# A change to a kernel

A Trainium2 kernel in raw Bass. Each change is traced through the code before it is run; then its result is given, and at the end why.

## The inputs

The reference program's inputs, by name, type and shape:

~~~text
L0_attn_hidden_states: float32 [8, 512, 128]
L0_attn_Wq: float32 [128, 128]
L0_attn_Wk: float32 [128, 128]
L0_attn_Wv: float32 [128, 128]
L0_attn_Wg: float32 [128, 128]
L0_attn_Wo: float32 [128, 128]
L0_attn_lepe_w: float32 [128, 1, 5]
L0_attn_lepe_b: float32 [128]
L0_ffn_shared_gate: float32 [256, 128]
L0_ffn_shared_up: float32 [256, 128]
L0_ffn_shared_down: float32 [128, 256]
L0_ffn_gate_w: float32 [8, 128, 256]
L0_ffn_up_w: float32 [8, 128, 256]
L0_ffn_down_w: float32 [8, 256, 128]
L0_ffn_router_w: float32 [8, 128]
L0_ffn_routing_bias: float32 [8]
~~~

## The kernel

This version passes the check below. Parts that the changes do not touch are left out, as marked.

~~~python
from contextlib import ExitStack
import numpy as np
import concourse.bass as bass
from concourse import mybir
P = 128
ALU = mybir.AluOpType
ACT = mybir.ActivationFunctionType
AX = mybir.AxisListType
F32 = mybir.dt.float32
F32R = mybir.dt.float32r
BF16 = mybir.dt.bfloat16
I32 = mybir.dt.int32
B, S, D = 8, 512, 128
T = S // P
NH, DK = 8, 16
E = 8
I = 256
HALVES = I // P
GU = 2 * I
EW = 2 * GU + I
TAPS = 5
PAD = TAPS // 2
VW = D + 2
EPS = 1e-5
# ... lines 25 to 31 stand in the diff
NG = {l: len(GROUPS[l]) for l in (1, 3)}
XT, XB, HB, YB, GB = 4, 6, 4, 3, 2
YG = 3
def blocks(l, g):
    first, end = GROUPS[l][g]
    return 2 * T * (end - first) + E - 1
def pairs(l, g):
    return (blocks(l, g) + 1) // 2
def group_of(l, b):
    return next(g for g, (first, end) in enumerate(GROUPS[l]) if first <= b < end)
class Plan:
    def __init__(self):
        self.units, self.stage, self.load_at = [], {}, {}
        self.special, self.ready, self.pool = [], {}, 0.0
        st = self.stage
        for b, t in enumerate(STARTS):
            st["ln", 1, b], st["root", 1, b], st["shift", 1, b], st["norm", 1, b] = t, t + 0.2, t + 0.4, t + 0.5
            st["turn", 1, b], st["hi", 1, b], st["lo", 1, b] = t + 0.8, t + 1.0, t + 1.2
            self.router(1, b, t + 1.3)
            self.special += [(t + 2, ("S", 1, b, 0)), (t + 2.1, ("S", 1, b, 1))]
        todo = [(l, g) for l in (1, 3) for g in range(NG[l])]
        while todo or self.special:
            k = len(self.units)
            self.special.sort()
            if self.special and self.special[0][0] <= k:
                u = self.special.pop(0)[1]
                self.units.append(u)
                if u[0] == "A":
                    self.attention(u[1], u[2], k)
                continue
            group = todo[0] if todo else None
            if group in self.ready and k >= self.ready[group] + 1.5:
                l, g = group
                done = sum(1 for u in self.units if u and u[:3] == ("R", l, g))
                self.units.append(("R", l, g, done))
                self.load_at[l, g, done] = max(k - 4, self.ready[group] + 0.1)
                if done + 1 == pairs(l, g):
                    todo.pop(0)
                    self.gather(l, g, k + 3.4)
                    if l == 1:
                        for b in range(*GROUPS[1][g]):
                            self.before_attention(b, st["combine", 1, b] + 0.6)
                continue
            self.units.append(None)
    def router(self, l, b, t):
        st = self.stage
        st["logits", l, b], st["bias", l, b] = t, t + 0.2
        g = group_of(l, b)
        if b + 1 == GROUPS[l][g][1]:
            st["clamp", l, g], st["sigmoid", l, g] = t + 0.3, t + 0.4
            st["probs", l, g], st["rank", l, g] = t + 0.6, t + 0.9
            self.scatter(l, g, t + 1.3)
# ... lines 84 to 97 stand in the diff
                self.pool += PER_DMA
            st["combine", l, b] = self.pool + 0.8
            st["store", b] = self.pool + 1.5
    def norm(self, l, b, t):
        st = self.stage
        st["ln", l, b], st["root", l, b], st["shift", l, b], st["norm", l, b] = t, t + 0.6, t + 1.0, t + 1.1
        st["turn", l, b], st["hi", l, b], st["lo", l, b] = t + 1.5, t + 1.7, t + 1.9
    def before_attention(self, b, t):
        self.norm(2, b, t)
        self.special.append((t + 2.2, ("A", b, "KV")))
    def attention(self, b, which, k):
        st = self.stage
        if which == "KV":
            st["k_tok", b], st["v_tok", b], st["rope", b] = k + 0.6, k + 0.8, k + 1.1
            self.special.append((k + 1, ("A", b, "Q")))
        elif which == "Q":
            st["q_cos", b], st["q_sin", b], st["q_add", b] = k + 0.8, k + 1.1, k + 2.1
            self.special.append((k + 1, ("A", b, "VG")))
        else:
            for name, at in (("vT", 0.8), ("og", 0.9), ("conv0", 1.1), ("tap1", 1.4), ("tap2", 1.8), ("tap3", 2.2),
                             ("tap4", 2.6), ("kv", 1.8), ("mask", 2.1), ("den", 2.4), ("invert", 2.6),
                             ("rden_turn", 2.8), ("rdenT", 3.0), ("num", 2.9), ("spread", 3.2), ("rden_bc", 3.4),
                             ("attend", 3.8), ("gate", 4.0), ("out", 4.5), ("add", 4.8)):
                st[name, b] = k + at
            self.norm(3, b, k + 4.9)
            self.router(3, b, k + 7.0)
            self.special += [(k + 8, ("S", 3, b, 0)), (k + 8.1, ("S", 3, b, 1))]
    def tenth(self, name, *key):
        return int(round(10 * self.stage[(name, *key)]))
def build(nc, x, wq, wqp, wk, wv, wg, wo, lepe_w, lepe_b, sgate, sup, sdown, gate_w, up_w, down_w,
          router, rbias, cos_f, sin_f, cos_t, sin_t, blockmask, headmask, expand, tri, ident_in, earlier,
          block_rows, rising, out):
    plan = Plan()
    units = plan.units
    slot_of = {u: k for k, u in enumerate(units) if u}
    routed = [u for u in units if u and u[0] == "R"]
    nth_routed = {u: n for n, u in enumerate(routed)}
    hidden_units = [u for u in units if u and u[0] in "RS"]
    nth_hidden = {u: n for n, u in enumerate(hidden_units)}
    shared = [u[1:3] for u in units if u and u[0] == "S" and u[3] == 1]
    nth_shared = {lb: n for n, lb in enumerate(shared)}
    nth_unit = {u: n for n, u in enumerate([u for u in units if u])}
    turns = sorted([(l, b) for l in (1, 2, 3) for b in range(B)], key=lambda lb: plan.stage[("turn", *lb)])
    xt_of = {lb: n % XT for n, lb in enumerate(turns)}
    first_slot = int(np.floor(min(plan.stage.values())))
    end_slot = int(np.ceil(max(plan.stage.values()))) + 3
    def last_reader(l, b):
        return ("A", b, "VG") if l == 2 else ("S", l, b, 1)
    with ExitStack() as ctx:
        def sb(name, shape, dt=F32):
            return ctx.enter_context(nc.sbuf_tensor(name, shape, dt))
        def ps(name, shape=(P, 512)):
            return ctx.enter_context(nc.psum_tensor(name, list(shape), F32))
        def sem(name):
            return ctx.enter_context(nc.semaphore(name))
# ... lines 153 to 164 left out
        QQ, KV, VG = slice(0, 2 * D), slice(2 * D, 4 * D), slice(3 * D, 5 * D)
# ... lines 166 to 208 left out
        hT = [sb(f"hT{i}", [P, 512]) for i in range(2)]
        ys = [sb(f"ys{i}", [P, 2, D]) for i in range(YB)]
        yg = [sb(f"yg{i}", [P, 2, T, D]) for i in range(YG)]
        k_rot = sb("k_rot", [P, T, D])
        v_tok = sb("v_tok", [P, T, VW])
        vT = [sb(f"vT{i}", [P, S + 2 * PAD]) for i in range(2)]
        vsum = [sb(f"vsum{i}", [P, 1]) for i in range(2)]
        ogate = [sb(f"ogate{i}", [P, S]) for i in range(2)]
        kv_bd, ks_bd = sb("kv_bd", [P, D]), sb("ks_bd", [P, NH])
        den, rden = sb("den", [P, T * NH]), sb("rden", [P, T * NH])
        rdenT = sb("rdenT", [T * NH, P])
        conv, att, oT, k_tok, ks_, qc, qs, q_rot, rden_bc = [raw[:, n] for n in range(9)]
        k_tok, ks_ = [ap.rearrange("p (t d) -> p t d", t=T) for ap in (k_tok, ks_)]
        room = [max(2 * pairs(l, g) for l in (1, 3) if g < NG[l]) * P for g in range(max(NG.values()))]
        sorted_rows = [nc.dram_tensor(f"x_sorted{g}", [n, D], F32).ap() for g, n in enumerate(room)]
        x_sorted = {(l, g): sorted_rows[g][0:2 * pairs(l, g) * P] for l, g in groups}
        y_sorted = {lg: nc.dram_tensor("y_sorted%d_%d" % lg, [2 * pairs(*lg) * P, D], F32).ap() for lg in groups}
        x_loaded = [sem(f"x_loaded{b}") for b in range(B)]
        shared_loaded, router_loaded, ident_loaded = sem("shared_loaded"), sem("router_loaded"), sem("ident_loaded")
        w_loaded = [sem(f"w_loaded{n}") for n in range(E // 2)]
        attn_loaded, const_loaded = sem("attn_loaded"), sem("const_loaded")
        zero_set, blanked = sem("zero_set"), [sem(f"blanked{g}") for g in range(len(room))]
        router_hi_done, router_lo_done = sem("router_hi_done"), sem("router_lo_done")
        shared_hi_done, shared_lo_done = sem("shared_hi_done"), sem("shared_lo_done")
# ... lines 233 to 239 stand in the diff
        hT_ready, hT_done, y_ready, y_copied = sem("hT_ready"), sem("hT_done"), sem("y_ready"), sem("y_copied")
        shared_ready, updated = sem("shared_ready"), [sem(f"updated{b}") for b in range(B)]
        ln_link = {l: sem(f"ln_link{l}") for l in (1, 2, 3)}
        rstd_done = {l: sem(f"rstd_done{l}") for l in (1, 2, 3)}
        shift_done = {l: sem(f"shift_done{l}") for l in (1, 2, 3)}
        xn_done = {l: sem(f"xn_done{l}") for l in (1, 2, 3)}
        xnT_ready = {l: sem(f"xnT_ready{l}") for l in (1, 2, 3)}
        xt_hi_done = {l: sem(f"xt_hi_done{l}") for l in (1, 2, 3)}
        xt_lo_done = {l: sem(f"xt_lo_done{l}") for l in (1, 2, 3)}
        logits_ready = {l: sem(f"logits_ready{l}") for l in (1, 3)}
        bias_link = {l: sem(f"bias_link{l}") for l in (1, 3)}
        logits_read = {l: sem(f"logits_read{l}") for l in (1, 3)}
        clamped = {l: sem(f"clamped{l}") for l in (1, 3)}
        sig_done = {l: sem(f"sig_done{l}") for l in (1, 3)}
        route_link = {l: sem(f"route_link{l}") for l in (1, 3)}
        chosen_done = {l: sem(f"chosen_done{l}") for l in (1, 3)}
        weigh_link = {l: sem(f"weigh_link{l}") for l in (1, 3)}
        counts_ready = {l: sem(f"counts_ready{l}") for l in (1, 3)}
        counts_read = {l: sem(f"counts_read{l}") for l in (1, 3)}
        place_link = {l: sem(f"place_link{l}") for l in (1, 3)}
        places_done = {l: sem(f"places_done{l}") for l in (1, 3)}
        offsets_done = {l: sem(f"offsets_done{l}") for l in (1, 3)}
        scattered = {lg: sem("scattered%d_%d" % lg) for lg in groups}
# ... lines 263 to 270 left out
        o_sum_done, oT_done, proj_ready = sem("o_sum_done"), sem("oT_done"), sem("proj_ready")
        stored = sem("stored")
        def wait(eng, s, value):
            if value > 0:
                eng.wait_ge(s, value)
        def update(l, b, step):
            early = plan.tenth("combine", l, b) < 10 * (slot_of["S", l, b, 1] + 2) + 2
            order = (("first", "second", "shared") if early else ("shared", "first", "second"))
            if step == "attention":
                return 4
            return (0 if l == 1 else 4) + order.index(step) + 1
        def freed(k):
            u = units[k]
            if u is None:
                return None
            if u[0] == "R":
                return (y_copied, nth_routed[u] + 1), (h_done, nth_hidden[u] + 1)
            if u[0] == "S":
                return (h_done, nth_hidden[u] + 1), (h_done, nth_hidden[u] + 1)
            b = u[1]
            return {"Q": ((q_cos_done, b + 1), (q_sin_done, b + 1)), "VG": ((vT_done, b + 1), (og_done, b + 1)),
                    "KV": ((v_tok_done, b + 1), (v_tok_done, b + 1))}[u[2]]
        def place(*items):
            at = {}
# ... lines 295 to 300 stand in the diff
            for tenth in range(10 * first_slot, 10 * end_slot):
                if tenth % 10 in fixed:
                    fixed[tenth % 10](tenth // 10)
                for piece in at.get(tenth, ()):
                    piece()
        block = ctx.enter_context(nc.Block())
        aw_raw, router_raw = raw_attn[:, 0:NA * D], raw_attn[:, NA * D:]
        @block.sync
        def _(sp):
            def load_x(b):
                sp.dma_start(X[:, b], x[b].rearrange("(t p) d -> p t d", p=P)).then_inc(x_loaded[b], 16)
            def load_pair(u):
                def piece():
                    _, l, g, n = u
                    r = nth_routed[u]
                    if n == 0:
                        sp.wait_ge(scattered[l, g], 16 * 2 * tiles[l, g])
                    wait(sp, xbt_ready, r - XB + 1)
                    sp.dma_start(xb[r % XB][:], x_sorted[l, g][2 * n * P:2 * (n + 1) * P].rearrange("(j p) d -> p j d", p=P)
                                 ).then_inc(xb_loaded[r % XB], 16)
                return piece
            def store_pair(k):
                u = unit_at(k - 2)
                if not u or u[0] != "R":
                    return
                _, l, g, n = u
# ... lines 327 to 368 left out
            for o, src in enumerate((wq, wqp, wk, wv, wg)):
# ... lines 370 to 377 left out
            items = [(int(round(10 * plan.load_at[u[1:]])), load_pair(u)) for u in routed]
            items += [(plan.tenth("store", b), store_out(b)) for b in range(B)]
            run(place(*items), {3: store_pair})
            sp.wait_ge(stored, 16 * B)
        @block.tensor
        def _(pe):
            held = {}
            def take(bank, done, value):
                if bank in held:
                    pe.wait_ge(*held[bank])
                held[bank] = (done, value)
# ... lines 389 to 393 left out
            def find_experts(k):
# ... lines 395 to 397 left out
                _, l, g, n = u
# ... lines 399 to 402 left out
                _, expert[nth_routed[u]] = nc.values_load_multi_w_load_instructions(
                    offsets[l, g][0:1, 2 * n:2 * n + 2], engines=[mybir.EngineType.PE], min_val=0, max_val=(E - 1) * EW)
            def pair_turn(k):
# ... lines 406 to 408 left out
                _, l, g, n = u
                r = nth_routed[u]
                pe.wait_ge(xb_loaded[r % XB], 16 * (r // XB + 1))
                wait(pe, xbt_lo_done, r)
                for j in range(2):
                    mm = pe.transpose(xt_ps[:, j * P:(j + 1) * P], xb[r % XB][:, j], ident[:])
                mm.then_inc(xbt_ready, 1)
            def front(k, j):
# ... lines 417 to 419 left out
                before = next((freed(i) for i in range(k - 2, -1, -2) if units[i]), None)
                bank = gu[k % 2]
                if before:
                    pe.wait_ge(*before[j])
                if u[0] == "R":
# ... lines 425 to 428 left out
                    lo = w_flat[:, bass.ds(v + GU, GU)].bitcast(F32R)
                    pe.matmul(bank[:, j], xbt_hi[r % 2][:, at], hi, start=True, stop=False)
                    pe.matmul(bank[:, j], xbt_lo[r % 2][:, at], hi, start=False, stop=False)
                    mm = pe.matmul(bank[:, j], xbt_hi[r % 2][:, at], lo, start=False, stop=True)
                elif u[0] == "S":
                    _, l, b, half = u
                    pe.wait_ge(xt_lo_done[l], b + 1)
                    if l == 1 and b == 0:
                        pe.wait_ge(shared_lo_done, 1)
                    at = slice(j * I + half * P, j * I + half * P + P)
                    mm = product3(bank[:, j], sw_hi[:, at], sw_lo[:, at], xt_hi[xt_of[l, b]][:], xt_lo[xt_of[l, b]][:],
                                  True, True)
                else:
                    _, b, which = u
                    pe.wait_ge(xt_lo_done[2], b + 1)
                    if b == 0:
                        pe.wait_ge(attn_lo_done, 1)
                    m_hi, m_lo = xt_hi[xt_of[2, b]], xt_lo[xt_of[2, b]]
                    if which == "KV":
                        for t in (2 * j, 2 * j + 1):
                            at = slice(t * P, (t + 1) * P)
                            mm = product3(bank[:, j, (t % 2) * 2 * D:(t % 2 + 1) * 2 * D], m_hi[:, at], m_lo[:, at],
                                          aw_hi[:, KV], aw_lo[:, KV], True, True)
                    else:
# ... lines 453 to 460 stand in the diff
                    return
                pe.wait_ge(h_done, nth_hidden[u] + 1)
                take("ht", hT_done, nth_routed[u] + 1)
                for q in range(4):
                    mm = pe.transpose(ht_ps[:, q * P:(q + 1) * P], hs[nth_hidden[u] % HB][:, q * P:(q + 1) * P], ident[:])
                mm.then_inc(hT_ready, 1)
            def down(k):
                u = unit_at(k - 2)
                if not u or u[0] == "A" or (u[0] == "S" and u[3] == 0):
                    return
                if u[0] == "R":
                    r = nth_routed[u]
                    pe.wait_ge(hT_done, r + 1)
                    bank = gu[k % 2][:, 0]
                    for j in range(2):
                        for half in range(HALVES):
                            at = (2 * j + half) * P
                            mm = pe.matmul(bank[:, j * D:(j + 1) * D], hT[r % 2][:, at:at + P],
                                           w_flat[:, bass.ds(expert[r][j] + 2 * GU + half * D, D)],
                                           start=half == 0, stop=half == 1)
                    mm.then_inc(y_ready, 1)
                else:
                    _, l, b, _ = u
                    n = nth_hidden[u]
                    pe.wait_ge(h_done, n + 1)
                    take("ht", updated[b], update(l, b, "shared"))
                    for t in range(T):
                        for half in range(HALVES):
                            m = nth_hidden["S", l, b, half]
                            mm = pe.matmul(ht_ps[:, t * D:(t + 1) * D], hs[m % HB][:, t * P:(t + 1) * P],
                                           swd[:, half * D:(half + 1) * D], start=half == 0, stop=half == 1)
                    mm.then_inc(shared_ready, 1)
            def xn_turn(l, b):
                def piece():
                    pe.wait_ge(xn_done[l], b + 1)
                    take("m1", xt_lo_done[l], b + 1)
                    for t in range(T):
                        mm = pe.transpose(m1[:, t * P:(t + 1) * P], xn[:, b, t], ident[:])
                    mm.then_inc(xnT_ready[l], 1)
                return piece
            def logits(l, b):
                def piece():
                    pe.wait_ge(xt_lo_done[l], b + 1)
                    take("m0", logits_read[l], b + 1)
                    hi, lo = xt_hi[xt_of[l, b]], xt_lo[xt_of[l, b]]
                    for t in range(T):
# ... lines 507 to 509 left out
                        mm = pe.matmul(m0[:, 2 * t * E:(2 * t + 1) * E], lo[:, at], router_cut[:, 0], start=False, stop=True)
                    mm.then_inc(logits_ready[l], 1)
                return piece
            def count(l, g):
                def piece():
# ... lines 515 to 521 left out
                    for t in range(n):
                        mm = pe.matmul(m0[:, (t + 1) * E:(n + 1) * E].rearrange("p (t e) -> p t e", e=E), ones_bf[:],
                                       c[:, t:t + 1, :].to_broadcast([P, n - t, E]), start=False, stop=t == n - 1)
                    mm.then_inc(counts_ready[l], 1)
                return piece
            def kv(b):
                def piece():
# ... lines 529 to 531 left out
                    for t in range(T):
                        mm = pe.matmul(m0[:, 0:VW], k_rot[:, t, :], v_tok[:, t, :], start=t == 0, stop=t == T - 1)
                    mm.then_inc(kv_ready, 1)
                return piece
            def denominators(b):
                def piece():
# ... lines 538 to 540 left out
                    for t in range(T):
                        mm = pe.matmul(m1[:, t * NH:(t + 1) * NH], q_rot[:, t * P:(t + 1) * P], ks_bd[:],
                                       start=True, stop=True)
                    mm.then_inc(den_ready, 1)
                return piece
            def rden_turn(b):
# ... lines 547 to 551 left out
            def spread(b):
                def piece():
                    pe.wait_ge(rdenT_done, b + 1)
                    take("m1", rbc_done, b + 1)
                    for t in range(T):
                        mm = pe.matmul(m1[:, t * P:(t + 1) * P], expd[:, t, :], rdenT[:], start=True, stop=True)
                    mm.then_inc(rbc_ready, 1)
# ... lines 559 to 566 left out
            def out_project(b):
                def piece():
                    pe.wait_ge(oT_done, b + 1)
                    take("m0", updated[b], 4)
                    for t in range(T):
                        mm = pe.matmul(m0[:, t * D:(t + 1) * D], oT[:, t * P:(t + 1) * P], wo_sb[:],
                                       start=True, stop=True)
                    mm.then_inc(proj_ready, 1)
# ... lines 575 to 578 left out
            items = [(plan.tenth("turn", l, b), xn_turn(l, b)) for l, b in turns]
            items += [(plan.tenth("logits", l, b), logits(l, b)) for l in (1, 3) for b in range(B)]
            items += [(plan.tenth("count", l, g), count(l, g)) for l, g in groups]
            for name, make in (("kv", kv), ("den", denominators), ("rden_turn", rden_turn), ("num", numerators),
                               ("spread", spread), ("out", out_project)):
                items += [(plan.tenth(name, b), make(b)) for b in range(B)]
            run(place(*items), {0: down, 3: lambda k: front(k, 1), 5: hidden_turn, 6: pair_turn, 7: lambda k: front(k, 0),
                                8: find_experts})
        @block.scalar
        def _(act):
            def copy(dst, src, ready, value, done, *free):
                def piece():
                    act.wait_ge(ready, value)
                    for s, n in free:
                        wait(act, s, n)
                    nc.scalar.activation(dst, src, ACT.Copy).then_inc(done, 1)
                return piece
            def y_copy(k):
# ... lines 597 to 601 left out
                wait(act, y_stored[r % YB], 16 * (r // YB))
                nc.scalar.activation(ys[r % YB][:].rearrange("p j d -> p (j d)"), gu[k % 2][:, 0, 0:2 * D],
                                     ACT.Copy).then_inc(y_copied, 1)
            def pair_hi(k):
# ... lines 606 to 610 left out
                if r >= 2:
                    act.wait_ge(gu_ready, nth_unit[routed[r - 2]] + 1)
                nc.scalar.activation(xbt_hi[r % 2][:], xt_ps[:, 0:2 * P], ACT.Copy).then_inc(xbt_hi_done, 1)
            def silu(k):
                u = unit_at(k)
                if not u or u[0] == "A":
                    return
                n = nth_hidden[u]
                act.wait_ge(gu_ready, nth_unit[u] + 1)
                wait(act, h_done, n - GB + 1)
# ... lines 621 to 624 left out
                nc.scalar.activation(dst, src, ACT.Silu).then_inc(silu_done, 1)
            def hT_copy(k):
# ... lines 627 to 631 left out
                wait(act, y_ready, r - 1)
                nc.scalar.activation(hT[r % 2][:], ht_ps[:], ACT.Copy).then_inc(hT_done, 1)
            def round_xn(l, b):
                n = turns.index((l, b))
                free = ()
                if n >= XT:
                    free = ((gu_ready, nth_unit[last_reader(*turns[n - XT])] + 1),)
                return copy(xt_hi[xt_of[l, b]][:], m1[:], xnT_ready[l], b + 1, xt_hi_done[l], *free)
            def normalize(l, b):
                def piece():
# ... lines 642 to 647 left out
                    for t in range(T):
                        ins = nc.scalar.activation(xn[:, b, t], X[:, b, t], ACT.Identity, bias=shifts[:, l, b % 2, t:t + 1],
# ... lines 650 to 659 left out
            def tokens(b, which):
                u = ("A", b, "KV")
                src = gu[slot_of[u] % 2][:].rearrange("p j (t w d) -> p (j t) w d", t=2, w=2)
                if which == 0:
                    return copy(k_tok, src[:, :, 0], gu_ready, nth_unit[u] + 1, k_copied, (k_link, 2 * b),
                                (w_lo_done, E))
                return copy(v_tok[:, :, 0:D], src[:, :, 1], gu_ready, nth_unit[u] + 1, v_tok_done, (kv_ready, b), (pads_set, 1))
            def values_T(b):
                def piece():
                    u = ("A", b, "VG")
                    act.wait_ge(gu_ready, nth_unit[u] + 1)
                    wait(act, conv_link, 4 * (b - 1))
                    wait(act, att_done, b - 1)
# ... lines 673 to 676 left out
            def out_gate(b):
                u = ("A", b, "VG")
                return copy(ogate[b % 2][:], gu[slot_of[u] % 2][:, 1], gu_ready, nth_unit[u] + 1, og_done, (oT_done, b - 1))
            def first_tap(b):
                def piece():
                    act.wait_ge(vT_done, b + 1)
                    wait(act, o_sum_done, b)
                    if b == 0:
                        act.wait_ge(const_loaded, 160)
                    nc.scalar.activation(conv, vT[b % 2][:, 0:S], ACT.Identity, bias=tap_bias[:, 0:1],
# ... lines 687 to 699 left out
            items = [(1 + 3 * e, cut_weights(e)) for e in range(E)]
            items += [(130, copy(aw_hi[:], aw_raw, attn_loaded, 80, attn_hi_done))]
            items += [(plan.tenth("norm", l, b), normalize(l, b)) for l, b in turns]
            items += [(plan.tenth("hi", l, b), round_xn(l, b)) for l, b in turns]
            items += [(plan.tenth("sigmoid", l, g), sigmoids(l, g)) for l, g in groups]
            for b in range(B):
                items += [(plan.tenth("k_tok", b), tokens(b, 0)), (plan.tenth("v_tok", b), tokens(b, 1)),
                          (plan.tenth("vT", b), values_T(b)), (plan.tenth("og", b), out_gate(b)),
                          (plan.tenth("conv0", b), first_tap(b)),
                          (plan.tenth("rdenT", b), copy(rdenT[:], m0[0:T * NH, 0:P], rdenT_ready, b + 1, rdenT_done, (rbc_ready, b))),
                          (plan.tenth("rden_bc", b), copy(rden_bc, m1[:], rbc_ready, b + 1, rbc_done, (att_done, b), (shared_lo_done, 1)))]
            run(place(*items), {2: y_copy, 6: hT_copy, 7: pair_hi, 9: silu})
        @block.gpsimd
        def _(pool):
# ... lines 714 to 717 left out
                return ap[:].rearrange("p t (o d) -> p t o d", o=1)[:, :, :, a:b].to_broadcast([P, T, NH, b - a])
            def rope(b):
                def cos_part():
                    pool.wait_ge(k_copied, b + 1)
                    wait(pool, kv_ready, b)
                    nc.gpsimd.tensor_tensor(heads(k_rot[:], 0, DK), heads(k_tok, 0, DK), table(cost, 0, DK), ALU.mult)
                def sin_part():
                    nc.gpsimd.tensor_tensor(heads(ks_, 0, half), heads(k_tok, half, DK), table(sint, 0, half),
                                            ALU.mult).then_inc(k_link, 1)
                    nc.gpsimd.tensor_tensor(heads(ks_, half, DK), heads(k_tok, 0, half), table(sint, half, DK),
                                            ALU.mult).then_inc(k_link, 1)
                def add_parts():
                    pool.wait_ge(k_link, 2 * b + 2)
                    nc.gpsimd.tensor_tensor(k_rot[:], k_rot[:], ks_, ALU.add).then_inc(k_rot_done, 1)
                return cos_part, sin_part, add_parts
            def add_q(b):
                def piece():
                    pool.wait_ge(q_cos_done, b + 1)
                    pool.wait_ge(q_sin_done, b + 1)
                    wait(pool, num_ready, b)
                    nc.gpsimd.tensor_tensor(q_rot, qc, qs, ALU.add).then_inc(q_rot_done, 1)
                return piece
            def root(l, b):
                def piece():
# ... lines 742 to 749 stand in the diff
                    pool.wait_ge(xn_done[l], b + 1)
                    pool.wait_ge(places_done[l], g + 1)
                    if n == 0 and l == 1:
                        pool.wait_ge(blanked[g], 16 * -(-room[g] // (2 * T * D)))
                    if n == 0 and l == 3 and g < NG[1]:
                        pool.wait_ge(xbt_ready, nth_routed["R", 1, g, pairs(1, g) - 1] + 1)
                    nc.gpsimd.indirect_dma_start(
                        x_sorted[l, g], bass.IndirectOffsetOnAxis(places[l, g][:, k, t:t + 1], 0),
                        xn[:, b, t % T], None).then_inc(scattered[l, g], 16)
                return piece
            def gather(l, b, n):
                def piece():
                    g = group_of(l, b)
                    first = GROUPS[l][g][0]
                    k, t = n // T, n % T
                    slot = b % YG
                    if n == 0:
                        r = nth_routed["R", l, g, pairs(l, g) - 1]
                        for i in range(YB):
                            pool.wait_ge(y_stored[i], 16 * ((r - i) // YB + 1))
                        old = (l, b - YG) if b >= YG else ((1, max(c for c in range(B) if c % YG == slot)) if l == 3 else None)
# ... lines 771 to 776 stand in the diff
                return piece
            nc.gpsimd.memset(yg[1][:], 0.0).then_inc(zero_set, 1)
            nc.gpsimd.memset(minus_half[:], -0.5).then_inc(half_set, 1)
            nc.gpsimd.memset(ones_bf[:], 1.0).then_inc(ones_set, 1)
            nc.gpsimd.memset(vT[0][:], 0.0)
            nc.gpsimd.memset(vT[1][:], 0.0)
            nc.gpsimd.memset(v_tok[:], 1.0).then_inc(pads_set, 1)
            pool.wait_ge(half_set, 1)
            def cut_weights(e):
                def piece():
                    pool.wait_ge(w_hi_done, e + 1)
                    nc.gpsimd.tensor_tensor(w[:, e, GU:2 * GU].bitcast(F32R), raw[:, e], w[:, e, 0:GU],
                                            ALU.subtract).then_inc(w_lo_done, 1)
                return piece
            items = [(2 + 3 * e, cut_weights(e)) for e in range(E)]
            items += [(plan.tenth("root", l, b), root(l, b)) for l, b in turns]
            for l, g in groups:
                items += [(plan.tenth("scatter", l, g, n), scatter(l, g, n)) for n in range(2 * tiles[l, g])]
            for b in range(B):
                items += [(plan.tenth("gather", l, b, n), gather(l, b, n)) for l in (1, 3) for n in range(2 * T)]
                items += [(plan.tenth("rope", b), rope(b)), (plan.tenth("q_add", b), add_q(b))]
            run(place(*items), {})
        @block.vector
        def _(dve):
# ... lines 801 to 813 left out
            def pair_lo(k):
# ... lines 815 to 819 left out
                if r >= 2:
                    dve.wait_ge(gu_ready, nth_unit[routed[r - 2]] + 1)
                v.tensor_tensor(xbt_lo[r % 2][:], xt_ps[:, 0:2 * P], xbt_hi[r % 2][:].bitcast(F32),
                                ALU.subtract).then_inc(xbt_lo_done, 1)
            def hidden(k):
                u = unit_at(k)
                if not u or u[0] == "A":
                    return
                n = nth_hidden[u]
                dve.wait_ge(silu_done, n + 1)
# ... lines 830 to 835 left out
                if u[0] == "R":
                    v.tensor_tensor(hs[n % HB][:].rearrange("p (j i) -> p j i", j=2),
                                    gs[n % GB][:].rearrange("p (j i) -> p j i", j=2), gu[k % 2][:, :, I:GU],
                                    ALU.mult).then_inc(h_done, 1)
                else:
                    v.tensor_tensor(hs[n % HB][:], gs[n % GB][:], gu[k % 2][:, 1], ALU.mult).then_inc(h_done, 1)
            def flat(ap):
                return ap.rearrange("p t d -> p (t d)")
            def add_shared(k):
# ... lines 845 to 847 left out
                _, l, b, _ = u
                dve.wait_ge(shared_ready, nth_shared[l, b] + 1)
                wait(dve, updated[b], update(l, b, "shared") - 1)
                v.scalar_tensor_tensor(out=flat(X[:, b]), in0=ht_ps[:], scalar=0.5, in1=flat(X[:, b]),
                                       op0=ALU.mult, op1=ALU.add).then_inc(updated[b], 1)
            def combine(l, b):
                def part(k, step):
                    def piece():
# ... lines 856 to 858 left out
                        wait(dve, updated[b], update(l, b, step) - 1)
                        at = (b - GROUPS[l][group_of(l, b)][0]) * T
                        for t in range(T):
                            ins = v.scalar_tensor_tensor(out=X[:, b, t], in0=yg[b % YG][:, k, t],
                                                         scalar=wsel[l, group_of(l, b)][:, k, at + t:at + t + 1], in1=X[:, b, t],
                                                         op0=ALU.mult, op1=ALU.add)
# ... lines 865 to 867 left out
            def ln(l, b):
# ... lines 869 to 882 left out
                moments = (link(partial), link(aggregate),
                           link(lambda: v.tensor_scalar(ve[:, l, b % 2], m[:, :, 1], EPS, None, ALU.add)))
# ... lines 885 to 889 left out
            def cut_xn(l, b):
                def piece():
# ... lines 892 to 894 left out
                    if n >= XT:
                        dve.wait_ge(gu_ready, nth_unit[last_reader(*turns[n - XT])] + 1)
                    v.tensor_tensor(xt_lo[i][:], m1[:], xt_hi[i][:].bitcast(F32), ALU.subtract).then_inc(xt_lo_done[l], 1)
                return piece
            def biased(l, b):
                def piece():
# ... lines 901 to 905 left out
                    v.tensor_tensor(rows, halves[:, :, 0],
                                    rbias_sb[:].rearrange("p (o e) -> p o e", o=1).to_broadcast([P, T, E]),
                                    ALU.add).then_inc(bias_link[l], 1)
                    dve.wait_ge(bias_link[l], b + 1)
                    v.tensor_tensor(rows, rows, halves[:, :, 1], ALU.add).then_inc(logits_read[l], 1)
                return piece
            def route(l, g):
                link = chain(route_link[l], g * ROUTE_LINKS)
                n, end = tiles[l, g], GROUPS[l][g][1]
                p, oh, top = pr[:, 0:n], onehot[l, g][:], m_top[:, :, 0:n]
                def spread(ap):
                    return ap.rearrange("p (t o) -> p t o", o=1).to_broadcast([P, n, E])
                first_wins = rising_sb[:].rearrange("p (o e) -> p o e", o=1).to_broadcast([P, n, E])
                def clamp():
                    dve.wait_ge(logits_read[l], end)
# ... lines 921 to 925 left out
                def branches():
                    dve.wait_ge(sig_done[l], g + 1)
                    v.tensor_tensor(pt[:, 0, 0:n], pt[:, 0, 0:n], pt[:, 2, 0:n], ALU.mult)
                    return v.tensor_scalar(pt[:, 1, 0:n], pt[:, 1, 0:n], 0.5, 0.5, ALU.mult, ALU.add)
# ... lines 930 to 934 left out
                def best(k, src):
                    return (link(lambda: v.tensor_reduce(top[:, k], src, AX.X, ALU.max)),
                            link(lambda: v.tensor_tensor(found[:, 0:n], src, spread(top[:, k]), ALU.is_equal)),
                            link(lambda: v.tensor_tensor(found[:, 0:n], found[:, 0:n], first_wins, ALU.mult)),
                            link(lambda: v.tensor_reduce(lead[:, 0:n], found[:, 0:n], AX.X, ALU.max)),
                            link(lambda: v.tensor_tensor(oh[:, k], first_wins, spread(lead[:, 0:n]), ALU.is_equal)))
                probs = (link(inverse), link(branches), link(branch_of),
                         link(lambda: v.tensor_tensor(p, pt[:, 0, 0:n], pt[:, 1, 0:n], ALU.add)))
                ranks = (*best(0, p),
                         link(lambda: v.scalar_tensor_tensor(out=rest[:, 0:n], in0=oh[:, 0], scalar=-4.0, in1=p,
                                                             op0=ALU.mult, op1=ALU.add)),
                         *best(1, rest[:, 0:n]))
                assert len(link.made) == ROUTE_LINKS
                def choose():
                    dve.wait_ge(route_link[l], (g + 1) * ROUTE_LINKS)
                    v.memset(chosen[l, g][:, n], 0.0)
                    v.tensor_tensor(chosen[l, g][:, 0:n], oh[:, 0], oh[:, 1], ALU.add).then_inc(chosen_done[l], 1)
                wlink = chain(weigh_link[l], g * 3)
                weights = (wlink(lambda: v.tensor_tensor(psum2[:, 0:n], top[:, 0], top[:, 1], ALU.add)),
# ... lines 954 to 959 left out
            def positions(l, g):
                n, nb = tiles[l, g], 2 * pairs(l, g)
                link = chain(place_link[l], g * PLACE_LINKS)
                count = m0[:, 0:(n + 1) * E].rearrange("p (t e) -> p t e", e=E)
                earlier_experts = tri_sb[:]
                def up_to_block():
                    dve.wait_ge(counts_ready[l], g + 1)
                    return v.tensor_scalar(padded[:], count[:, n], float(P - 1), None, ALU.add)
                def based():
                    dve.wait_ge(place_link[l], g * PLACE_LINKS + 4)
                    v.tensor_tensor(place_f[:, 0:n], count[:, 0:n],
                                    base[:].rearrange("p (o e) -> p o e", o=1).to_broadcast([P, n, E]),
                                    ALU.add).then_inc(counts_read[l], 1)
# ... lines 973 to 977 left out
                def reduce():
                    return v.tensor_reduce(spot_f[:, :, 0:n], sel_f[:, :, 0:n], AX.X, ALU.add)
# ... lines 980 to 982 left out
                spots = (link(up_to_block),
# ... lines 984 to 988 left out
                         link(lambda: v.tensor_reduce(base[:], prod[:], AX.X, ALU.add)),
# ... lines 990 to 994 left out
                def offset():
                    dve.wait_ge(place_link[l], (g + 1) * PLACE_LINKS)
                    v.tensor_scalar(offsets[l, g][:], nexp[:, 0:nb], -1.0, float(EW), ALU.add,
                                    ALU.mult).then_inc(offsets_done[l], 1)
                experts = (link(reach), link(lambda: v.tensor_reduce(nexp[:, 0:nb], reached[:, 0:nb], AX.X, ALU.add)), offset)
                assert len(link.made) == PLACE_LINKS
                return spots, experts
            def q_part(b, j, table, dst, done):
                def piece():
                    u = ("A", b, "Q")
                    dve.wait_ge(gu_ready, nth_unit[u] + 1)
                    wait(dve, q_rot_done, b)
# ... lines 1007 to 1009 left out
                    v.tensor_tensor(dst, gu[slot_of[u] % 2][:, j], table[:], ALU.mult).then_inc(done, 1)
                return piece
            def add_tap(b, j):
                def piece():
# ... lines 1014 to 1017 left out
                    v.scalar_tensor_tensor(out=conv, in0=vT[b % 2][:, j:j + S], scalar=taps[:, j:j + 1], in1=conv,
                                           op0=ALU.mult, op1=ALU.add).then_inc(conv_link, 1)
                return piece
            def mask_kv(b):
                def piece():
                    dve.wait_ge(kv_ready, b + 1)
                    wait(dve, num_ready, b)
# ... lines 1025 to 1027 left out
            def invert(b):
                def piece():
                    dve.wait_ge(den_ready, b + 1)
                    v.tensor_scalar(den[:], m1[:, 0:T * NH], float(S), None, ALU.add).then_inc(den_link, 1)
                    dve.wait_ge(den_link, b + 1)
                    wait(dve, rdenT_ready, b)
                    v.reciprocal(rden[:], den[:]).then_inc(rden_done, 1)
                return piece
            def attend(b):
                def piece():
# ... lines 1038 to 1040 left out
                    wait(dve, oT_done, b)
                    v.scalar_tensor_tensor(out=att, in0=m0[:], scalar=vsum[b % 2][:, 0:1], in1=rden_bc,
                                           op0=ALU.add, op1=ALU.mult).then_inc(att_done, 1)
                return piece
            def apply_gate(b):
                def piece():
                    dve.wait_ge(att_done, b + 1)
                    dve.wait_ge(conv_link, 4 * b + 4)
                    v.tensor_tensor(att, att, conv, ALU.add).then_inc(o_sum_done, 1)
                    dve.wait_ge(o_sum_done, b + 1)
                    dve.wait_ge(og_done, b + 1)
                    wait(dve, proj_ready, b)
                    v.tensor_tensor(oT, att, ogate[b % 2][:], ALU.mult).then_inc(oT_done, 1)
                return piece
            def add_attention(b):
                def piece():
                    dve.wait_ge(proj_ready, b + 1)
                    dve.wait_ge(updated[b], 3)
                    v.tensor_tensor(flat(X[:, b]), m0[:], flat(X[:, b]), ALU.add).then_inc(updated[b], 1)
# ... lines 1060 to 1071 left out
            items = [(-22, cut_shared), (135, cut_attn), (-21, consts)]
            for l, b in turns:
                moments, shift = ln(l, b)
                items += [(plan.tenth("ln", l, b), moments), (plan.tenth("shift", l, b), shift),
                          (plan.tenth("lo", l, b), cut_xn(l, b))]
            for l, g in groups:
                clamp, probs, ranks, weights = route(l, g)
                spots, experts = positions(l, g)
                items += [(plan.tenth("clamp", l, g), clamp), (plan.tenth("probs", l, g), probs),
                          (plan.tenth("rank", l, g), ranks), (plan.tenth("place", l, g), spots),
                          (plan.tenth("table", l, g), experts), (plan.tenth("weigh", l, g), weights)]
                for b in range(*GROUPS[l][g]):
                    items += [(plan.tenth("bias", l, b), biased(l, b)), (plan.tenth("combine", l, b), combine(l, b))]
            for b in range(B):
                items += [(plan.tenth("q_cos", b), q_part(b, 0, cosf, qc, q_cos_done)),
                          (plan.tenth("q_sin", b), q_part(b, 1, sinf, qs, q_sin_done))]
                items += [(plan.tenth(f"tap{j}", b), add_tap(b, j)) for j in range(1, TAPS)]
                items += [(plan.tenth("mask", b), mask_kv(b)), (plan.tenth("invert", b), invert(b)),
                          (plan.tenth("attend", b), attend(b)), (plan.tenth("gate", b), apply_gate(b)),
                          (plan.tenth("add", b), add_attention(b))]
            run(place(*items), {2: add_shared, 8: pair_lo, 9: hidden})
    return nc
def shape_constants():
    f = np.float32
    inv = (f(1.0) / f(10000.0) ** (np.arange(0, DK, 2, dtype=f) / f(DK))).astype(f)
    freq = np.arange(S, dtype=f)[:, None] * inv[None, :]
    emb = np.concatenate([freq, freq], axis=-1)
    cos, sin = np.cos(emb).astype(f), np.sin(emb).astype(f)
    sin[:, :DK // 2] *= f(-1.0)
    head = np.arange(D) // DK
    scale = f(DK ** -0.5)
    expand = np.zeros((T * NH, T, D), f)
# ... lines 1104 to 1106 left out
    return {
        "cos_f": np.ascontiguousarray(np.tile(cos, (1, NH)).T), "sin_f": np.ascontiguousarray(np.tile(sin, (1, NH)).T),
        "cos_t": cos, "sin_t": sin,
        "blockmask": (head[:, None] == head[None, :]).astype(f) * scale,
        "headmask": (head[:, None] == np.arange(NH)[None, :]).astype(f) * scale,
        "expand": expand,
        "tri": (np.arange(E)[None, :] < np.arange(E)[:, None]).astype(f).reshape(1, E * E),
        "ident_in": np.eye(P, dtype=f),
        "earlier": np.triu(np.ones((P, P), f), 1),
        "rising": np.arange(E, 0, -1, dtype=f).reshape(1, E),
        "block_rows": (np.arange(64, dtype=f) * f(P)).reshape(1, 64),
    }
def kernel(**inputs):
    import concourse.bacc as bacc
    from concourse.bass_utils import run_bass_kernel_spmd
    a = {n: np.asarray(v) for n, v in inputs.items()}
# ... lines 1123 to 1135 left out
    for name, array in arrays.items():
        named[f"{name}_dram"] = np.ascontiguousarray(array)
# ... lines 1138 to 1142 left out
~~~

## The check

Each version is built for the chip and then run in the instruction-level simulator with its race detector on. The run must end, and the outputs must be finite and agree with the reference within bounds. A version can fail by a data race, a semaphore race, a deadlock, NaN or inf, wrong values, a read of memory that it has not written, or a refusal by the build. The simulator fills memory that was never written with NaN and refuses most reads of bytes that still belong to an earlier tile.

## Change 1, to the kernel above

~~~diff
--- before.py
+++ after.py
@@ -25,7 +25,7 @@
 LN_LINKS = 3
 ROUTE_LINKS = 15
 PLACE_LINKS = 8
-PER_DMA = 0.4
+PER_DMA = 0.5
 STARTS = (-2.6, -2.2, 3.0, 4.0, 11.0, 13.0, 22.0, 24.0)
 NA = 5
 GROUPS = {1: ((0, 2), (2, 4), (4, 6), (6, 8)), 3: ((0, 2), (2, 4), (4, 6), (6, 8))}
@@ -84,14 +84,17 @@
     def scatter(self, l, g, t):
         st = self.stage
         st["count", l, g], st["place", l, g], st["table", l, g], st["weigh", l, g] = t, t + 0.2, t + 0.5, t + 0.8
-        self.pool = max(t + 0.6, self.pool)
+        self.pool = self.half_slot(max(t + 0.6, self.pool))
         for n in range(2 * T * (GROUPS[l][g][1] - GROUPS[l][g][0])):
             st["scatter", l, g, n] = self.pool
             self.pool += PER_DMA
         self.ready[l, g] = self.pool + 0.5
+    @staticmethod
+    def half_slot(t):
+        return np.ceil(2 * t - 0.2) / 2 + 0.1
     def gather(self, l, g, t):
         st = self.stage
-        self.pool = max(t, self.pool)
+        self.pool = self.half_slot(max(t, self.pool))
         for b in range(*GROUPS[l][g]):
             for n in range(2 * T):
                 st["gather", l, b, n] = self.pool
@@ -233,7 +236,7 @@
         w_hi_done, w_lo_done = sem("w_hi_done"), sem("w_lo_done")
         attn_hi_done, attn_lo_done = sem("attn_hi_done"), sem("attn_lo_done")
         earlier_done, half_set, ones_set, pads_set = sem("earlier_done"), sem("half_set"), sem("ones_set"), sem("pads_set")
-        gu_ready, silu_done, h_done = sem("gu_ready"), sem("silu_done"), sem("h_done")
+        half_ready, gu_ready, silu_done, h_done = sem("half_ready"), sem("gu_ready"), sem("silu_done"), sem("h_done")
         xb_loaded = [sem(f"xb_loaded{i}") for i in range(XB)]
         y_stored = [sem(f"y_stored{i}") for i in range(YB)]
         xbt_ready, xbt_hi_done, xbt_lo_done = sem("xbt_ready"), sem("xbt_hi_done"), sem("xbt_lo_done")
@@ -295,6 +298,8 @@
             for tenth, pieces in sorted(items, key=lambda item: item[0]):
                 at.setdefault(tenth, []).extend(pieces if isinstance(pieces, tuple) else (pieces,))
             return at
+        def nth_before(k):
+            return sum(1 for u in units[:max(k, 0)] if u)
         def unit_at(k):
             return units[k] if 0 <= k < len(units) else None
         def run(at, fixed):
@@ -453,8 +458,7 @@
                         base_col = (QQ if which == "Q" else VG).start
                         at = slice(base_col + j * D, base_col + (j + 1) * D)
                         mm = product3(bank[:, j], aw_hi[:, at], aw_lo[:, at], m_hi[:], m_lo[:], True, True)
-                if j == 0:
-                    mm.then_inc(gu_ready, 1)
+                mm.then_inc(gu_ready if j == 0 else half_ready, 1)
             def hidden_turn(k):
                 u = unit_at(k - 1)
                 if not u or u[0] != "R":
@@ -742,8 +746,16 @@
                     pool.wait_ge(ln_link[l], (b + 1) * LN_LINKS)
                     nc.gpsimd.tensor_tensor(rstd[:, l, b % 2], ve[:, l, b % 2], minus_half[:], ALU.pow).then_inc(rstd_done[l], 1)
                 return piece
+            def pace(tenth):
+                done = nth_before(tenth // 10)
+                if tenth % 10 < 5:
+                    wait(pool, half_ready, done)
+                else:
+                    wait(pool, gu_ready, done)
             def scatter(l, g, n):
                 def piece():
+                    if (l, g) != (1, 0):
+                        pace(plan.tenth("scatter", l, g, n))
                     first = GROUPS[l][g][0]
                     t, k = n // 2, n % 2
                     b = first + t // T
@@ -771,6 +783,7 @@
                         if old:
                             pool.wait_ge(updated[old[1]], update(*old, "second"))
                     at = (b - first) * T + t
+                    pace(plan.tenth("gather", l, b, n))
                     nc.gpsimd.indirect_dma_start(
                         yg[slot][:, k, t], None, y_sorted[l, g],
                         bass.IndirectOffsetOnAxis(places[l, g][:, k, at:at + 1], 0)).then_inc(gathered[b], 16)
~~~

### Trace

1. The diff in its order.
 - `PER_DMA` goes from 0.4 to 0.5.
 - `Plan.scatter` and `Plan.gather` round the pool time with the new `half_slot`.
 - A semaphore `half_ready` is added.
 - `nth_before(k)` counts the non-empty units before slot k.
 - `front` now increments `half_ready` for j = 1 and still `gu_ready` for j = 0.
 - `pace` makes GpSimd wait on one of the two before each scatter (except group (1,0)) and each gather.
 - No buffer, bank or shape changes. The stage times move.

2. Does `half_slot` ever move time backwards, or give a tenth that `pace` reads wrongly? ceil(2t - 0.2)/2 is at least t - 0.1, so adding 0.1 gives at least t. The first group has `STARTS` -2.2, router time -0.9 and scatter t 0.4. The pool time is half_slot(1.0) = ceil(1.8)/2 + 0.1 = 1.1. Its 16 scatters stand at 1.1, 1.6, ... 8.6, and the pool time becomes 9.1. A float error at 9.1 gives 9.1 or 9.6, and both are on the grid. All tenths therefore end in 1 or 6, and none is negative. `int(round(...))` accepts the numpy float. Closed.

3. Does each `front` leave `mm` bound for j = 1? The routed, shared, KV and Q/VG branches all assign `mm` for either j. Each unit gives one increment of `half_ready` at k.3 and one of `gu_ready` at k.7 from `run(... {3: front(k, 1), 7: front(k, 0)})`. Lines 417 to 419 are left out. The slot is still fixed by `down` at k.0 for unit k-2 and by `before`, which asks for `y_copied` of that unit: a front for unit k one slot earlier would wait for its own later `down`. So unit k is computed in slot k.

4. Can different increments meet a `half_ready` wait? Only TensorE increments it, by 1 per unit. The Trainium skill's TensorE page says matmuls start and complete in program order, so value n means the first n units' j = 1 halves. `gu_ready` keeps its old meaning, since the j = 0 half is still issued last. `silu`, `round_xn` and `cut_xn` wait on it unchanged. No semaphore race here.

5. Space for one more semaphore. The printed lists give about 28 for loads, blanking and cuts, 9 rings, 21 in the dictionaries over three layers, 26 in those over two, 8 `scattered`, 8 `updated`, 8 `gathered` and some tens more. The sum stays under the 256 on the core, of which some are reserved.

6. Plan by hand.
 - Shared units take slots 0 to 3 and 5 to 8.
 - Group (1,0) is ready at 9.6, so its first routed unit is at k = 12 (9.6 + 1.5 = 11.1).
 - Slots 13 to 16 are shared. Slots 17 to 23 hold routed units 1 to 7, slots 24 to 27 are shared, and 28 to 31 hold routed units 8 to 11 (blocks = 16 + 7 = 23, 12 pairs).
 - Scatters of (1,1) run from about 9.1 to 16.6, of (1,2) from about 17.1, and of (1,3) from about 27.1 to 34.6.
 - The gather of (1,0) asks for 34.4 and starts near 35.1.

7. Deadlock, first trips: can a paced scatter wait for a unit that needs a later GpSimd piece? The scatter at 9.1 waits for `half_ready` >= 8, that is slots 0 to 8. Slots 7 and 8 need `xt_lo_done[1]` >= 4, whose root for b = 3 is on GpSimd at 4.2, earlier. The scatter at 13.1 waits for 9 units, including the routed one in slot 12. That needs the scatters of (1,0), issued by 8.6, and the weight cuts at 0.2 to 2.3. The scatter at 14.1 includes the shared unit of b = 4, whose root stands at 11.2. The scatter at 16.1 needs b = 5, root at 13.2. All earlier in the queue.

8. Middle trip, through the sync queue. `load_pair` with n = 0 blocks SP at ready + 0.1 or later until all scatters land. The last scatter is planned at ready - 1.0 and waits for a unit in the slot before it. That unit may need `y_copied`, and `y_copy` may need `y_stored` of three routed units back. Those stores stand on SP before the blocking load. No cycle.

9. Gather trip. With last routed unit k, the gather starts at k+3.6 at the earliest. `pace` asks for `gu_ready` of the unit in slot k+2, issued at (k+2).7. The `y_stored` waits concern unit k, stored at about (k+2).3. An .1 gather asks only for the j = 1 half, issued at .3 of the slot before. In general, tenth k.1 looks back to (k-1).3 and k.6 to (k-1).7, always earlier in the plan.

10. Attention and layer 3. An A unit needs the norm of layer 2, planned after combine, hence after that block's gathers; its root is 0.6 after the norm start. KV, Q and VG come after. The rope add at KV+1.1 and `add_q` at Q+2.1 precede `kv` at VG+1.8 and `den` at VG+2.4, since VG is at least Q+1. Layer 3's root is at VG+5.5, its shared units at VG+8 or later, and its scatters at VG+8.9 or later. The pace there can include S(3,b,0), whose inputs have been made by then.

11. Does the shifted plan break a ring? `XT` = 4: block 4's rounding at 12.0 waits for the shared unit in slot 1, block 7's for slot 8, and (2,0) near slot 41 for slot 14. The (2,b) turns inside a group are now 4 slots apart rather than 3.2, so reuse is looser. For `yg`, `old` is, from block 3 of a layer on, the combine of the gather three blocks back; all layer 1 gathers precede layer 3's because `todo` is ordered. `x_sorted` reuse still waits on `xbt_ready` of the old group's last pair.

12. Update order: `update` compares combine with slot+2 and .2. Combine now lands on .4 or .9, so no tie occurs, and DVE's own order agrees with the computed one. PSUM `take` follows the emitted order, so m0, m1 and ht remain guarded. `pace` only adds waits and opens no new memory access.

13. Weighing: no buffer wait is removed and every added wait points back in the plan. The riskiest item is the unit-to-pool cycle, closed by `done = nth_before(tenth // 10)` excluding the current slot. What remains is risk from left-out lines whose fixed orders might depend on the old spacing. The forecast is a pass.

Verdict before the run: it passes the check (chance of passing: 87 in 100).

### Result

The version deadlocked.

~~~text
DeadlockException: Deadlock detected!
simulate(): machine quiescent with 22 timeline(s) still parked — deadlock:
  Core 0: PE waits for DVE, DVE waits for PE.
  Core 0: PE is stuck at I-3390 (Matmult, kernel.py:546): xt_lo_done3 (Sem183) is 0 and must be >= 1. DVE I-14444 (TensorTensor, kernel.py:910) would add 1, but comes 6 instructions after I-14435, where DVE is stuck; 7 more instructions would add to it.
  Core 0: DVE is stuck at I-14435 (TensorScalarPtr, kernel.py:1044): den_ready (Sem237) is 1 and must be >= 2. PE I-3393 (Matmult, kernel.py:546) would add 1, but comes 3 instructions after I-3390, where PE is stuck; 6 more instructions would add to it.
  Core 0: SP is stuck at I-221 (DMACopy, kernel.py:334): y_copied (Sem153) is 25 and must be >= 26. ACT I-10947 (Activation, kernel.py:607) would add 1, but comes 16 instructions after I-10924, where ACT is stuck; 70 more instructions would add to it.
  Core 0: PL is stuck at I-12691 (RegisterMove, just before kernel.py:787): gu_ready (Sem135) is 48 and must be >= 49. PE I-3418 (Mat
~~~

## Trying a fix

Line 546 is the matmul in `denominators`, 1044 the `tensor_scalar` in `invert`, 910 the one in `cut_xn`. Doubling `PER_DMA * 8` from 3.2 to 4 slots puts VG(0) in slot 46 and VG(1) in 50. `turn` (3,0) and `den` 1 then share 52.4. `turns` come first, so `den` waits in `take("m1", ...)` for `xt_lo_done3`, due at 52.8, while DVE's `invert` at 52.6 waits for `den_ready` 2. The message is cut in PL's line. The same spacing hits m0: `num` at 52.9 holds it until `attend` at 53.8, `logits` (3,0) follows at 53.0, and `bias` at 53.2 precedes `attend`. A repair must put `den` before the turn and `num` after `logits`. Moving these offsets keeps the unit plan and pacing; moving layer 3's one slot later would collide at VG spacing 5 (58, 63).

~~~diff
--- before.py
+++ after.py
@@ -119,6 +119,6 @@
         else:
             for name, at in (("vT", 0.8), ("og", 0.9), ("conv0", 1.1), ("tap1", 1.4), ("tap2", 1.8), ("tap3", 2.2),
-                             ("tap4", 2.6), ("kv", 1.8), ("mask", 2.1), ("den", 2.4), ("invert", 2.6),
-                             ("rden_turn", 2.8), ("rdenT", 3.0), ("num", 2.9), ("spread", 3.2), ("rden_bc", 3.4),
+                             ("tap4", 2.6), ("kv", 1.8), ("mask", 2.1), ("den", 2.3), ("invert", 2.5),
+                             ("rden_turn", 2.8), ("rdenT", 3.0), ("num", 3.1), ("spread", 3.2), ("rden_bc", 3.4),
                              ("attend", 3.8), ("gate", 4.0), ("out", 4.5), ("add", 4.8)):
                 st[name, b] = k + at
~~~

With `den` at 52.3, `invert` at 52.5 frees m1 for the turn at 52.4, whose `hi` comes at 52.6. On m0 the order becomes `rdenT` 53.0, `logits` 53.0, `bias` 53.2, `num` 53.1, `attend` 53.8, with no backward wait. VG slots 46, 50, 58, 63 and 90, 94, 102, 107 give spacings 4, 8 and 5, all clear by hand. No buffer or semaphore is added. Left-out lines of `numerators` and `denominators` remain the risk, so a pass is likely. Chance of passing: 80 in 100.

The patched version passed the check.

The pass, with no chip run, confirms the moves of `den`, `invert` and `num` together. The move of `num` was not tested alone, the message reports only the m1 cycle, and `num`'s take of m0 stands in left-out lines. The patch cures the order and keeps the pacing, moving `num` 0.2 later. "Doubling" is false: 3.2 becomes 4. `cut_xn` is a `tensor_tensor`. "No backward wait" is false in plan times: `num` (53.1) needs `bias` (53.2), as the turn (52.4) needs `invert` (52.5), but neither closes a cycle. "Must" is too strong: a holder may also stay first if its reader goes before the piece that needs the next holder and waits, directly or through another engine, for nothing that PE issues behind the next take. `count` would collide at spacing 5 after a group's last block.

## Why change 1 failed

Both queues are in order, so a bank's holder must be released by a piece that stands, on the reading engine, before any piece that needs the next holder. `norm`, `router` and `attention` fix those times, and `place` sorts the item lists by them; `run` emits them, and the stable sort decides a tie.

At `PER_DMA = 0.4` the first two VG slots are 43 and 46. There `den` at 48.4 and `invert` at 48.6 precede the turn at 49.4, and `attend` at 49.8 precedes `logits` at 50.0. No line enforced that distance; the old gather spacing supplied it.

A chip would hang too (not run): the Trainium skill's page on debugging hangs names unsatisfiable semaphore waits as a cause, and its engine pages give in-order matmuls and a strict FIFO for VectorE.

The trace in hindsight. Step 12 failed: "PSUM `take` follows the emitted order, so m0, m1 and ht remain guarded". It assumed that a guard against races is also satisfiable, without comparing PE's order of holders with DVE's order of releases. Step 11 noticed that the blocks move from 3.2 to 4 slots apart and called reuse "looser". Step 10 wrote down `den` at VG+2.4 but never set it against the previous block's `turn` at VG+6.4.

Step 6 is also wrong. Scatters of (1,3) start at `half_slot(27.2)` = 27.6 and the last stands at 35.1, and the gathers start at 35.6, not near 35.1. Step 13 chose the GpSimd pacing as the riskiest item, but the patched version keeps every `pace` wait and passes.

To carry over. When a change to planned timing moves pieces that share a PSUM bank or another buffer, compare for each pair of holders the order of takes on the writing engine with the order of releases on the reading engine, ties included. A guard that prevents a race can close a cycle.
